# Gated graph attention and graph convolution layer with normalised residual output

A Trainium2 kernel in raw Bass, and a series of changes to it. Each change is traced through the code, then its result is given.

The kernel projects the node features into 16 row tiles `r_hi` and `r_lo`, each value split into two F16 parts. It then walks four blocks of 512 output rows, and each block accumulates 16 column tiles into the PSUM banks `att` and `gcn`. The Vector engine writes masked scores into `f_32`, the Scalar engine exponentiates them and casts them to `f_hi`, and the Vector engine stores the remainder in `f_lo`. The Tensor engine multiplies these parts and the adjacency tiles, while the gates, tanh and row normalisation of the preceding block run between the next block's pairs. Explicit semaphores order the work: `fh_done` and `fl_done` count pairs, `unit_used` frees slots, `sums_done` announces finished banks, and `dve_step` separates dependent Vector instructions.

## The inputs

The reference program's inputs, by name, type and shape:

~~~text
x: float32 [2048, 256]
adj: float32 [2048, 2048]
L0_gnn_W_sa: float32 [256, 256]
L0_gnn_a_sa: float32 [1, 512]
L0_gnn_W_gcnb: float32 [256, 256]
L0_gnn_b_gcnb: float32 [256]
L0_gnn_Wa: float32 [1, 512]
L0_gnn_ba: float32 [1]
L0_gnn_Wb: float32 [1, 512]
L0_gnn_bb: float32 [1]
~~~

## The kernel

This version passes the check below.

~~~python
from contextlib import ExitStack
import math
import concourse.bass as bass
from concourse import mybir
F32 = mybir.dt.float32
F16 = mybir.dt.float16
BF16 = mybir.dt.bfloat16
ALU = mybir.AluOpType
ACT = mybir.ActivationFunctionType
AX = mybir.AxisListType
MAXABS = bass.bass_isa.ReduceOp.absmax
MAX = bass.bass_isa.ReduceOp.max
P = 128
N = 2048
D = 256
KT = D // P
JT = N // P
IB = 512
NB = N // IB
IT = IB // P
GJ = 4
NG = JT // GJ
RC = 2 * D + 4
HC = D + 1
G0 = D + 2
GC = D + 2
ST = 8
SF = 8
LEAK = 0.01
EPS_SUM = 1e-5
EPS_VAR = 1e-5
S6_AFTER = 3
PRE_AT = (7, 10, 13)
PRE = 6
TAIL = 6
FSHIFT = 14 * math.log(2.0)
XTOP = 2.0 ** 14
RDOWN = 2.0 ** -21
BIG = 1e30
TINY = 1e-30
UNSCALE = 1.0 / (XTOP * XTOP * RDOWN)
def graph_layer(nc, xT, xrows, adjT, w_rhs, w_small, w_saT, a_cols, b_row, gate_bias, expo, out):
    with ExitStack() as ctx:
        def sb(name, shape, dt):
            return ctx.enter_context(nc.sbuf_tensor(name, shape, dt))
        def psum(name):
            return ctx.enter_context(nc.psum_tensor(name, [P, 512], F32))
        def sem(name):
            return ctx.enter_context(nc.semaphore(name))
        x_t = sb("x_t", [P, KT, N], F32)
        x_parts = sb("x_parts", [P, 2, KT * N], F16)
        x_hi, x_lo = x_parts[:, 0, :], x_parts[:, 1, :]
        w_f = sb("w_f", [P, KT, 2 * D], F32)
        w_hi = sb("w_hi", [P, KT, 2 * D], F16)
        w_lo = sb("w_lo", [P, KT, 2 * D], F16)
        w6 = sb("w6", [P, KT, 6], F32)
        wsat = sb("wsat", [P, KT, D], F32)
        acols = sb("acols", [P, KT, 2], F32)
        ones = sb("ones", [P, P], F32)
        vl_wide = sb("vl_wide", [P, KT, P], F32)
        peaks_x = sb("peaks_x", [P, NB], F32)
        peak_x = sb("peak_x", [P, 1], F32)
        peaks_w = sb("peaks_w", [P, 2], F32)
        peak_w = sb("peak_w", [P, 2], F32)
        top_x = sb("top_x", [P, 1], F32)
        top_w = sb("top_w", [P, 2], F32)
        inv_x = sb("inv_x", [P, 1], F32)
        inv_w = sb("inv_w", [P, 2], F32)
        scale_x = sb("scale_x", [P, 1], F32)
        scale_w = sb("scale_w", [P, 2], F32)
        w6_hi = sb("w6_hi", [P, KT, 6], F16)
        w6_lo = sb("w6_lo", [P, KT, 6], F16)
        unscale6 = sb("unscale6", [P, 1], F32)
        unscale = sb("unscale", [P, 1], F32)
        rscale = sb("rscale", [P, 1], F32)
        s6 = sb("s6", [P, JT, 6], F32)
        nsr = sb("nsr", [P, JT], F32)
        nsr_top = sb("nsr_top", [P, 1], F32)
        shift = sb("shift", [P, 1], F32)
        expo_f = sb("expo_f", [P, JT], F32)
        expo_q = sb("expo_q", [P, 1], F32)
        q = sb("q", [P, JT], F32)
        q_un = sb("q_un", [P, JT], F32)
        zc = sb("zc", [P, JT, 2], F32)
        zbias = sb("zbias", [P, 2], F32)
        bg = sb("bg", [P, D], F32)
        halfpow = sb("halfpow", [P, IT], F32)
        u_f = sb("u_f", [P, JT, 2], F32)
        sl_wide = sb("sl_wide", [P, N], F32)
        adj = sb("adj", [P, NB * JT * IB], F16)
        miss = sb("miss", [P, 2, GJ * IB], BF16)
        f_32 = sb("f_32", [P, SF, IB], F32)
        f_hi = sb("f_hi", [P, ST, IB], F16)
        f_lo = sb("f_lo", [P, ST, IB], F16)
        r_hi = sb("r_hi", [P, JT, RC], F16)
        r_lo = sb("r_lo", [P, JT, RC], F16)
        x_r = sb("x_r", [P, JT, D], F32)
        mix_a, mix_b, mix_c, th = (x_t[:, k, h * IT * D:(h + 1) * IT * D].rearrange("p (t d) -> p t d", t=IT)
                                   for k in range(KT) for h in range(2))
        late = x_parts[:].rearrange("p a b -> p (a b)").bitcast(F32)
        res = late[:, 0:IT * D].rearrange("p (t d) -> p t d", t=IT)
        att_s = late[:, IT * D:IT * (D + GC)].rearrange("p (t d) -> p t d", t=IT)
        gcn_s = late[:, IT * (D + GC):IT * (D + 2 * GC)].rearrange("p (t d) -> p t d", t=IT)
        z = sb("z", [P, IT, 2], F32)
        th_z = sb("th_z", [P, IT, 2], F32)
        gate = sb("gate", [P, IT, 2], F32)
        den = sb("den", [P, IT], F32)
        rden = sb("rden", [P, IT], F32)
        alpha = sb("alpha", [P, IT], F32)
        alpha2 = sb("alpha2", [P, IT], F32)
        beta = sb("beta", [P, IT], F32)
        stats = sb("stats", [P, IT, 6], F32)
        mean2 = sb("mean2", [P, IT], F32)
        spread = sb("spread", [P, IT], F32)
        diff = sb("diff", [P, IT], F32)
        diff2 = sb("diff2", [P, IT], F32)
        mean = sb("mean", [P, IT], F32)
        var_in = sb("var_in", [P, IT], F32)
        mv = sb("mv", [P, IT, 2], F32)
        var_eps = sb("var_eps", [P, IT], F32)
        rstd = sb("rstd", [P, IT], F32)
        nmr = sb("nmr", [P, IT], F32)
        att = [psum(f"att{i}") for i in range(IT)]
        gcn = [psum(f"gcn{i}") for i in range(IT)]
        v_loaded = sem("v_loaded")
        w_loaded = sem("w_loaded")
        misc_loaded = sem("misc_loaded")
        x_loaded = [sem(f"x_loaded{c}") for c in range(NB)]
        peak_parts = sem("peak_parts")
        rows_loaded = sem("rows_loaded")
        adj_dma = [sem(f"adj_dma{i}") for i in range(4)]
        adj_ready = sem("adj_ready")
        ones_set = sem("ones_set")
        v_done = sem("v_done")
        v_copied = sem("v_copied")
        vl_set = sem("vl_set")
        s6_done = sem("s6_done")
        s6_copied = sem("s6_copied")
        sl_done = sem("sl_done")
        sl_copied = sem("sl_copied")
        peak_w_done = sem("peak_w_done")
        peak_x_done = sem("peak_x_done")
        top_w_done = sem("top_w_done")
        top_x_done = sem("top_x_done")
        dve_step = sem("dve_step")
        scale_w_set = sem("scale_w_set")
        scale_x_set = sem("scale_x_set")
        w6_split = sem("w6_split")
        nsr_top_done = sem("nsr_top_done")
        shift_done = sem("shift_done")
        expo_set = sem("expo_set")
        q_done = sem("q_done")
        wh_done = sem("wh_done")
        w_split = sem("w_split")
        xh_done = sem("xh_done")
        xl_done = sem("xl_done")
        r_done = sem("r_done")
        rh_done = sem("rh_done")
        rl_done = sem("rl_done")
        r_cols = sem("r_cols")
        miss_set = sem("miss_set")
        relu_done = sem("relu_done")
        f32_done = sem("f32_done")
        fh_done = sem("fh_done")
        fl_done = sem("fl_done")
        sums_done = sem("sums_done")
        unit_used = sem("unit_used")
        att_out = sem("att_out")
        gcn_out = sem("gcn_out")
        z_set = sem("z_set")
        thz_done = sem("thz_done")
        gate_set = sem("gate_set")
        mixa_done = sem("mixa_done")
        mixc_done = sem("mixc_done")
        th_done = sem("th_done")
        var_set = sem("var_set")
        rstd_done = sem("rstd_done")
        norm_set = sem("norm_set")
        half_added = sem("half_added")
        mixb_done = sem("mixb_done")
        res_done = sem("res_done")
        stats_done = sem("stats_done")
        res_out = sem("res_out")
        stored = sem("stored")
        block = ctx.enter_context(nc.Block())
        x_hi3 = x_hi.rearrange("p (k i) -> p k i", k=KT)
        x_lo3 = x_lo.rearrange("p (k i) -> p k i", k=KT)
        r_banks = [*att, *gcn[2:]]
        def r_bank(t):
            return r_banks[t % len(r_banks)][:].rearrange("p (h d) -> p h d", h=2)
        def halves(r, t):
            return r[:, t, 0:2 * G0].rearrange("p (h d) -> p h d", h=2)[:, :, 0:D]
        def wait_sums(eng, b, it):
            if it == IT - 1 and not isinstance(b, int):
                eng.wait_ge(unit_used, b * JT + JT)
            else:
                eng.wait_ge(sums_done, b * (IT - 1) + it + 1)
        @block.sync
        def _(sp):
            sp.dma_start(wsat[:], w_saT).then_inc(v_loaded, 16)
            sp.dma_start(acols[:], a_cols).then_inc(v_loaded, 16)
            sp.dma_start(w6[:, :, 0:4], w_small).then_inc(v_loaded, 16)
            for c in range(NB):
                sp.dma_start(x_t[:, :, c * IB:(c + 1) * IB], xT[:, :, c * IB:(c + 1) * IB]).then_inc(x_loaded[c], 16)
                if c == 0:
                    sp.dma_start(w_f[:], w_rhs).then_inc(w_loaded, 16)
            sp.dma_start(zbias[:], gate_bias.partition_broadcast(P)).then_inc(misc_loaded, 16)
            sp.dma_start(bg[:], b_row.partition_broadcast(P)).then_inc(misc_loaded, 16)
            sp.dma_start(halfpow[:], expo.partition_broadcast(P)).then_inc(misc_loaded, 16)
            sp.wait_ge(adj_ready, NG)
            sp.dma_start(x_r[:], xrows).then_inc(rows_loaded, 16)
            with sp.Fori(0, NB - 1) as b:
                sp.wait_ge(res_out, b * IT + IT)
                sp.dma_start(out[:, bass.ds(b * IT, IT), :],
                             x_r[:, bass.ds(b * IT, IT), :]).then_inc(stored, 16)
            for m in range(JT - IT, JT):
                sp.wait_ge(res_out, m + 1)
                sp.dma_start(out[:, m, :], x_r[:, m, :]).then_inc(stored, 16)
            sp.wait_ge(stored, (NB - 1 + IT) * 16)
        @block.gpsimd
        def _(pool):
            def load_adj(n):
                pool.dma_start(adj[:, n * GJ * IB:(n + 1) * GJ * IB],
                               adjT[:, n * GJ * IB:(n + 1) * GJ * IB]).then_inc(adj_dma[n % 4], 16)
            def landed(n):
                pool.wait_ge(adj_dma[n % 4], 16 * (n // 4 + 1))
                pool.sem_inc(adj_ready, 1)
            pool.wait_ge(peak_w_done, 1)
            nc.gpsimd.partition_all_reduce(top_w[:], peak_w[:], P, MAXABS).then_inc(top_w_done, 1)
            pool.wait_ge(x_loaded[NB - 1], 16)
            load_adj(0)
            pool.wait_ge(peak_x_done, 1)
            nc.gpsimd.partition_all_reduce(top_x[:], peak_x[:], P, MAXABS).then_inc(top_x_done, 1)
            load_adj(1)
            landed(0)
            pool.wait_ge(nsr_top_done, 1)
            nc.gpsimd.partition_all_reduce(shift[:], nsr_top[:], P, MAX).then_inc(shift_done, 1)
            load_adj(2)
            load_adj(3)
            for n in range(4, NB * NG):
                load_adj(n)
                landed(n - 3)
            for n in range(NB * NG - 3, NB * NG):
                landed(n)
            pool.wait_ge(misc_loaded, 16 * 3)
            with pool.Fori(0, NB - 1) as b:
                pool.wait_ge(var_set, b + 1)
                nc.gpsimd.tensor_tensor(rstd[:], var_eps[:], halfpow[:], ALU.pow).then_inc(rstd_done, 1)
            for it in range(IT):
                pool.wait_ge(var_set, NB + it)
                nc.gpsimd.tensor_tensor(rstd[:, it:it + 1], var_eps[:, it:it + 1], halfpow[:, it:it + 1],
                                        ALU.pow).then_inc(rstd_done, 1)
        @block.scalar
        def _(act):
            def exp_f(p, h, jt):
                act.wait_ge(relu_done, 2 * p + h + 1)
                nc.scalar.activation(f_32[:, jt % SF, :], f_32[:, jt % SF, :], ACT.Exp,
                                     bias=expo_f[:, jt:jt + 1], scale=-(1.0 - LEAK)).then_inc(f32_done, 1)
            def cast_f(p, jt):
                act.wait_ge(f32_done, 2 * p + 2)
                if not isinstance(p, int) or 2 * p >= ST:
                    act.wait_ge(unit_used, 2 * p - ST + 2)
                nc.scalar.copy(f_hi[:, jt % ST:jt % ST + 2, :], f_32[:, jt % SF:jt % SF + 2, :])\
                  .then_inc(fh_done, 1)
            def pair(p, jt):
                exp_f(p, 0, jt)
                exp_f(p, 1, jt + 1)
                if not isinstance(p, int) or p >= 1:
                    cast_f(p - 1, (jt - 2) % JT)
            def sl_copy(c):
                act.wait_ge(sl_done, c + 1)
                nc.scalar.copy(sl_wide[:, c * IB:(c + 1) * IB], att[c][:]).then_inc(sl_copied, 1)
            def x_high(c):
                nc.scalar.activation(x_hi3[:, :, c * IB:(c + 1) * IB], x_t[:, :, c * IB:(c + 1) * IB], ACT.Copy,
                                     scale=scale_x[:]).then_inc(xh_done, 1)
            act.wait_ge(v_done, 1)
            nc.scalar.copy(w6[:, :, 4:6], gcn[0][:, 0:2 * KT].rearrange("p (k c) -> p k c", k=KT))\
              .then_inc(v_copied, 1)
            act.wait_ge(scale_w_set, 1)
            for k in range(KT):
                nc.scalar.activation(w_hi[:, k, :], w_f[:, k, :], ACT.Copy,
                                     scale=scale_w[:, 0:1]).then_inc(wh_done, 1)
            sl_copy(0)
            sl_copy(1)
            act.wait_ge(scale_x_set, 1)
            x_high(0)
            x_high(1)
            sl_copy(2)
            sl_copy(3)
            x_high(2)
            x_high(3)
            for t in range(JT):
                act.wait_ge(r_done, t + 1)
                nc.scalar.activation(halves(r_hi, t), r_bank(t), ACT.Copy, scale=RDOWN).then_inc(rh_done, 1)
                if t == S6_AFTER + 2:
                    act.wait_ge(expo_set, 1)
                    nc.scalar.activation(q[:], s6[:, :, 4], ACT.Exp, bias=expo_q[:], scale=-LEAK).then_inc(q_done, 1)
                if t in PRE_AT:
                    pair(PRE_AT.index(t), 2 * PRE_AT.index(t))
            for p in range(PRE // 2, JT // 2):
                pair(p, 2 * p)
                if p < IT + PRE // 2:
                    g = p - PRE // 2
                    act.wait_ge(rows_loaded, 16)
                    nc.scalar.activation(x_r[:, g * IT:(g + 1) * IT, :], x_r[:, g * IT:(g + 1) * IT, :],
                                         ACT.Copy, bias=0.5).then_inc(half_added, 1)
            def sums_copy(b):
                for it in range(IT):
                    wait_sums(act, b, it)
                    nc.scalar.copy(gcn_s[:, it, :], gcn[it][:, 0:GC]).then_inc(gcn_out, 1)
                    nc.scalar.copy(att_s[:, it, 0:HC], att[it][:, 0:HC]).then_inc(att_out, 1)
            def normalise(b):
                act.wait_ge(norm_set, b + 1)
                for it in range(IT):
                    nc.scalar.activation(x_r[:, bass.ds(b * IT + it, 1), :], res[:, it, :], ACT.Identity,
                                         scale=rstd[:, it:it + 1], bias=nmr[:, it:it + 1]).then_inc(res_out, 1)
            def tanh_gates(b):
                act.wait_ge(z_set, b + 1)
                nc.scalar.activation(th_z[:], z[:], ACT.Tanh, scale=0.5).then_inc(thz_done, 1)
            def gated_bias(it, gates):
                act.wait_ge(gate_set, gates)
                nc.scalar.activation(mix_a[:, it, :], bg[:], ACT.Copy,
                                     scale=gate[:, it, 1:2]).then_inc(mixa_done, 1)
            def tanh_mix(b, it):
                act.wait_ge(mixc_done, b * IT + it + 1)
                nc.scalar.activation(th[:, it, :], mix_c[:, it, :], ACT.Tanh, scale=0.5).then_inc(th_done, 1)
            act.wait_ge(misc_loaded, 16 * 3)
            with act.Fori(1, NB) as b:
                for h in range(JT // 2):
                    pair(b * (JT // 2) + h, 2 * h)
                    if h == 2:
                        sums_copy(b - 1)
                    if h == 3:
                        tanh_gates(b - 1)
                        gated_bias(0, b)
                        gated_bias(1, b)
                    if h == 4:
                        gated_bias(2, b)
                        gated_bias(3, b)
                        tanh_mix(b - 1, 0)
                    if h == 5:
                        tanh_mix(b - 1, 1)
                        tanh_mix(b - 1, 2)
                    if h == 6:
                        tanh_mix(b - 1, 3)
                    if h == 7:
                        normalise(b - 1)
            cast_f(NB * JT // 2 - 1, JT - 2)
            for it in range(IT):
                act.wait_ge(z_set, NB + it)
                nc.scalar.activation(th_z[:, it, :], z[:, it, :], ACT.Tanh, scale=0.5).then_inc(thz_done, 1)
                gated_bias(it, NB + it)
                tanh_mix(NB - 1, it)
        @block.vector
        def _(dve):
            chain = [0]
            def link(ins):
                chain[0] += 1
                ins.then_inc(dve_step, 1)
                dve.wait_ge(dve_step, chain[0])
            def missing(b, g):
                dve.wait_ge(adj_ready, b * NG + g + 1)
                nc.vector.tensor_scalar(miss[:, g % 2, :], adj[:, bass.ds((b * NG + g) * GJ * IB, GJ * IB)],
                                        0.0, BIG, ALU.is_equal, ALU.mult).then_inc(miss_set, 1)
            def masked_relu(n, b, jt):
                dve.wait_ge(miss_set, b * NG + jt // GJ + 1)
                nc.vector.scalar_tensor_tensor(
                    out=f_32[:, jt % SF, :], in0=sl_wide[:, bass.ds(b * IB, IB)], scalar=s6[:, jt, 5:6],
                    in1=miss[:, (jt // GJ) % 2, (jt % GJ) * IB:(jt % GJ + 1) * IB],
                    op0=ALU.add, op1=ALU.max).then_inc(relu_done, 1)
            def low_part(p, jt):
                dve.wait_ge(fh_done, p + 1)
                if not isinstance(p, int) or 2 * p >= ST:
                    dve.wait_ge(unit_used, 2 * p - ST + 2)
                nc.vector.tensor_tensor(f_lo[:, jt % ST:jt % ST + 2, :], f_32[:, jt % SF:jt % SF + 2, :],
                                        f_hi[:, jt % ST:jt % ST + 2, :], ALU.subtract).then_inc(fl_done, 1)
            def pair(p, b, jt):
                if jt % GJ == 0:
                    missing(b, jt // GJ)
                masked_relu(2 * p, b, jt)
                masked_relu(2 * p + 1, b, jt + 1)
                if not isinstance(p, int) or p >= 2:
                    low_part(p - 2, (jt - 4) % JT)
            def x_low(c):
                dve.wait_ge(xh_done, c + 1)
                nc.vector.scalar_tensor_tensor(
                    out=x_lo3[:, :, c * IB:(c + 1) * IB], in0=x_t[:, :, c * IB:(c + 1) * IB],
                    scalar=scale_x[:], in1=x_hi3[:, :, c * IB:(c + 1) * IB],
                    op0=ALU.mult, op1=ALU.subtract).then_inc(xl_done, 1)
            nc.vector.memset(ones[:], 1.0).then_inc(ones_set, 1)
            nc.vector.memset(r_hi[:, :, D:D + 2], 1.0).then_inc(r_cols, 1)
            dve.wait_ge(ones_set, 1)
            def peak_of_x(c):
                dve.wait_ge(x_loaded[c], 16)
                nc.vector.tensor_reduce(peaks_x[:, c:c + 1], x_t[:, :, c * IB:(c + 1) * IB], AX.XY, ALU.max,
                                        apply_absolute_value=True).then_inc(peak_parts, 1)
            peak_of_x(0)
            dve.wait_ge(v_copied, 1)
            for k in range(KT):
                nc.vector.tensor_scalar(vl_wide[:, k, :], ones[:], w6[:, k, 4:5], None,
                                        ALU.mult).then_inc(vl_set, 1)
            nc.vector.tensor_reduce(peaks_w[:, 1:2], w6[:], AX.XY, ALU.max, apply_absolute_value=True)
            dve.wait_ge(w_loaded, 16)
            link(nc.vector.tensor_reduce(peaks_w[:, 0:1], w_f[:], AX.XY, ALU.max, apply_absolute_value=True))
            nc.vector.tensor_tensor(peak_w[:, 0:1], peaks_w[:, 0:1], peaks_w[:, 1:2], ALU.max)
            nc.vector.tensor_scalar(peak_w[:, 1:2], peaks_w[:, 1:2], TINY, None, ALU.max).then_inc(peak_w_done, 1)
            peak_of_x(1)
            dve.wait_ge(top_w_done, 1)
            link(nc.vector.tensor_scalar(top_w[:, 0:1], top_w[:, 0:1], TINY, None, ALU.max))
            link(nc.vector.reciprocal(inv_w[:], top_w[:]))
            nc.vector.tensor_scalar(scale_w[:], inv_w[:], XTOP, None, ALU.mult).then_inc(scale_w_set, 1)
            peak_of_x(2)
            dve.wait_ge(scale_w_set, 1)
            link(nc.vector.tensor_scalar(w6_hi[:], w6[:], scale_w[:, 1:2], None, ALU.mult))
            nc.vector.scalar_tensor_tensor(out=w6_lo[:], in0=w6[:], scalar=scale_w[:, 1:2], in1=w6_hi[:],
                                           op0=ALU.mult, op1=ALU.subtract).then_inc(w6_split, 1)
            peak_of_x(3)
            dve.wait_ge(peak_parts, NB)
            link(nc.vector.tensor_reduce(peaks_x[:, 0:1], peaks_x[:], AX.X, ALU.max))
            nc.vector.tensor_scalar(peak_x[:], peaks_x[:, 0:1], TINY, None, ALU.max).then_inc(peak_x_done, 1)
            for k in range(KT):
                dve.wait_ge(wh_done, k + 1)
                nc.vector.scalar_tensor_tensor(out=w_lo[:, k, :], in0=w_f[:, k, :], scalar=scale_w[:, 0:1],
                                               in1=w_hi[:, k, :], op0=ALU.mult,
                                               op1=ALU.subtract).then_inc(w_split, 1)
            dve.wait_ge(top_x_done, 1)
            link(nc.vector.reciprocal(inv_x[:], top_x[:]))
            nc.vector.tensor_scalar(scale_x[:], inv_x[:], XTOP, None, ALU.mult).then_inc(scale_x_set, 1)
            nc.vector.tensor_scalar(unscale[:], top_x[:], top_w[:, 0:1], UNSCALE, ALU.mult, ALU.mult)
            nc.vector.tensor_scalar(unscale6[:], top_x[:], top_w[:, 1:2], 1.0 / (XTOP * XTOP), ALU.mult, ALU.mult)
            dve.wait_ge(scale_x_set, 1)
            link(nc.vector.tensor_scalar(rscale[:], scale_x[:], scale_w[:, 0:1], RDOWN, ALU.mult, ALU.mult))
            for c in range(NB):
                x_low(c)
            def small_columns():
                dve.wait_ge(s6_done, 1)
                nc.vector.tensor_scalar(s6[:], gcn[1][:, 0:JT * 6].rearrange("p (t c) -> p t c", t=JT),
                                        unscale6[:], None, ALU.mult).then_inc(s6_copied, 1)
                dve.wait_ge(s6_copied, 1)
                link(nc.vector.tensor_scalar(nsr[:], s6[:, :, 5], -LEAK, None, ALU.mult))
                nc.vector.tensor_reduce(nsr_top[:], nsr[:], AX.X, ALU.max).then_inc(nsr_top_done, 1)
                link(nc.vector.tensor_scalar(u_f[:], s6[:, :, 0:2], rscale[:], None, ALU.mult))
                link(nc.vector.tensor_copy(r_hi[:, :, G0 + D:G0 + D + 2], u_f[:]))
                nc.vector.tensor_tensor(r_lo[:, :, G0 + D:G0 + D + 2], u_f[:], r_hi[:, :, G0 + D:G0 + D + 2],
                                        ALU.subtract).then_inc(r_cols, 1)
                dve.wait_ge(misc_loaded, 16 * 3)
                for c in range(2):
                    nc.vector.tensor_scalar(zc[:, :, c], s6[:, :, 2 + c], zbias[:, c:c + 1], None, ALU.add)
            def exponents():
                dve.wait_ge(shift_done, 1)
                nc.vector.tensor_scalar(expo_q[:], shift[:], -FSHIFT, None, ALU.add)
                nc.vector.tensor_scalar(expo_f[:], nsr[:], shift[:], FSHIFT, ALU.subtract, ALU.add)\
                  .then_inc(expo_set, 1)
            dve.wait_ge(sl_copied, 1)
            for t in range(JT):
                dve.wait_ge(rh_done, t + 1)
                nc.vector.scalar_tensor_tensor(
                    out=halves(r_lo, t), in0=r_bank(t), scalar=RDOWN,
                    in1=halves(r_hi, t), op0=ALU.mult, op1=ALU.subtract).then_inc(rl_done, 1)
                if t == S6_AFTER:
                    small_columns()
                if t == S6_AFTER + 1:
                    exponents()
                if t in PRE_AT:
                    pair(PRE_AT.index(t), 0, 2 * PRE_AT.index(t))
            dve.wait_ge(q_done, 1)
            nc.vector.tensor_scalar(q_un[:], q[:], unscale[:], None, ALU.mult)
            for p in range(PRE // 2, JT // 2):
                pair(p, 0, 2 * p)
            base = chain[0]
            LINKS = 7
            def block_link(b, k, ins):
                ins.then_inc(dve_step, 1)
                dve.wait_ge(dve_step, base + b * LINKS + k + 1)
            def gates_in(b):
                dve.wait_ge(gcn_out, (b + 1) * IT + IT)
                nc.vector.scalar_tensor_tensor(out=z[:], in0=gcn_s[:, :, D:D + 2], scalar=unscale[:],
                                               in1=zc[:, bass.ds(b * IT, IT), :], op0=ALU.mult,
                                               op1=ALU.add).then_inc(z_set, 1)
                dve.wait_ge(att_out, (b + 1) * IT + IT)
                block_link(b, 0, nc.vector.tensor_tensor(den[:], att_s[:, :, D], q[:, bass.ds(b * IT, IT)],
                                                         ALU.mult))
                block_link(b, 1, nc.vector.tensor_scalar(den[:], den[:], EPS_SUM, None, ALU.add))
                block_link(b, 2, nc.vector.reciprocal(rden[:], den[:]))
                block_link(b, 3, nc.vector.tensor_tensor(alpha[:], rden[:], q_un[:, bass.ds(b * IT, IT)],
                                                         ALU.mult))
            def gates_out(b):
                dve.wait_ge(thz_done, b + 1)
                nc.vector.tensor_scalar(gate[:], th_z[:], 0.5, 0.5, ALU.mult, ALU.add).then_inc(gate_set, 1)
                dve.wait_ge(gate_set, b + 1)
                nc.vector.tensor_scalar(beta[:], gate[:, :, 1], unscale[:], None, ALU.mult)
                block_link(b, 4, nc.vector.tensor_tensor(alpha2[:], alpha[:], gate[:, :, 0], ALU.mult))
            def mix(b, it, gcn_in, att_in):
                dve.wait_ge(mixa_done, b * IT + it + 1)
                nc.vector.scalar_tensor_tensor(out=mix_b[:, it, :], in0=gcn_in, scalar=beta[:, it:it + 1],
                                               in1=mix_a[:, it, :], op0=ALU.mult,
                                               op1=ALU.add).then_inc(mixb_done, 1)
                dve.wait_ge(mixb_done, b * IT + it + 1)
                nc.vector.scalar_tensor_tensor(out=mix_c[:, it, :], in0=att_in, scalar=alpha2[:, it:it + 1],
                                               in1=mix_b[:, it, :], op0=ALU.mult,
                                               op1=ALU.add).then_inc(mixc_done, 1)
            def residual(b, it):
                dve.wait_ge(th_done, b * IT + it + 1)
                nc.vector.scalar_tensor_tensor(out=res[:, it, :], in0=th[:, it, :], scalar=0.5,
                                               in1=x_r[:, bass.ds(b * IT + it, 1), :], op0=ALU.mult,
                                               op1=ALU.add).then_inc(res_done, 1)
                dve.wait_ge(res_done, b * IT + it + 1)
                nc.vector.bn_stats(stats[:, it, :], res[:, it, :]).then_inc(stats_done, 1)
            def variance(b):
                dve.wait_ge(stats_done, b * IT + IT)
                nc.vector.tensor_tensor(mean2[:], stats[:, :, 1], stats[:, :, 4], ALU.add)
                nc.vector.tensor_tensor(spread[:], stats[:, :, 2], stats[:, :, 5], ALU.add)
                block_link(b, 5, nc.vector.tensor_tensor(diff[:], stats[:, :, 1], stats[:, :, 4], ALU.subtract))
                nc.vector.tensor_scalar(mean[:], mean2[:], 0.5, None, ALU.mult)
                nc.vector.tensor_scalar(var_in[:], spread[:], 1.0 / D, EPS_VAR, ALU.mult, ALU.add)
                block_link(b, 6, nc.vector.tensor_tensor(diff2[:], diff[:], diff[:], ALU.mult))
                nc.vector.scalar_tensor_tensor(out=var_eps[:], in0=diff2[:], scalar=0.25, in1=var_in[:],
                                               op0=ALU.mult, op1=ALU.add).then_inc(var_set, 1)
            def norm_bias(b):
                dve.wait_ge(rstd_done, b + 1)
                nc.vector.scalar_tensor_tensor(out=nmr[:], in0=mean[:], scalar=-1.0, in1=rstd[:], op0=ALU.mult,
                                               op1=ALU.mult).then_inc(norm_set, 1)
            dve.wait_ge(half_added, IT)
            dve.wait_ge(sl_copied, NB)
            with dve.Fori(1, NB) as b:
                for h in range(JT // 2):
                    pair(b * (JT // 2) + h, b, 2 * h)
                    if h == 3:
                        gates_in(b - 1)
                        gates_out(b - 1)
                    for it in {4: (0,), 5: (1, 2), 6: (3,)}.get(h, ()):
                        mix(b - 1, it, gcn_s[:, it, 0:D], att_s[:, it, 0:D])
                    for it in {5: (0,), 6: (1, 2), 7: (3,)}.get(h, ()):
                        residual(b - 1, it)
                    if h == 7:
                        variance(b - 1)
                        norm_bias(b - 1)
            low_part(NB * JT // 2 - 2, JT - 4)
            low_part(NB * JT // 2 - 1, JT - 2)
            chain[0] = base + (NB - 1) * LINKS
            def gates_of(it):
                m, one = (NB - 1) * IT + it, slice(it, it + 1)
                wait_sums(dve, NB - 1, it)
                nc.vector.scalar_tensor_tensor(out=z[:, it, :], in0=gcn[it][:, D:D + 2], scalar=unscale[:],
                                               in1=zc[:, m, :], op0=ALU.mult, op1=ALU.add).then_inc(z_set, 1)
                link(nc.vector.tensor_scalar(den[:, one], att[it][:, D:D + 1], q[:, m:m + 1], EPS_SUM, ALU.mult,
                                             ALU.add))
                link(nc.vector.reciprocal(rden[:, one], den[:, one]))
                dve.wait_ge(thz_done, NB + it)
                nc.vector.tensor_scalar(gate[:, it, :], th_z[:, it, :], 0.5, 0.5, ALU.mult,
                                        ALU.add).then_inc(gate_set, 1)
                dve.wait_ge(gate_set, NB + it)
                nc.vector.tensor_scalar(beta[:, one], gate[:, it, 1:2], unscale[:], None, ALU.mult)
                link(nc.vector.tensor_scalar(alpha2[:, one], rden[:, one], q_un[:, m:m + 1], gate[:, it, 0:1],
                                             ALU.mult, ALU.mult))
            def finish(it):
                m, one = (NB - 1) * IT + it, slice(it, it + 1)
                residual(NB - 1, it)
                dve.wait_ge(stats_done, m + 1)
                link(nc.vector.bn_aggr(mv[:, it, :], stats[:, it, :]))
                nc.vector.tensor_scalar(var_eps[:, one], mv[:, it, 1:2], EPS_VAR, None,
                                        ALU.add).then_inc(var_set, 1)
                dve.wait_ge(rstd_done, NB + it)
                nc.vector.tensor_scalar(x_r[:, m, :], res[:, it, :], mv[:, it, 0:1], rstd[:, one], ALU.subtract,
                                        ALU.mult).then_inc(res_out, 1)
            for it in range(IT):
                gates_of(it)
                mix(NB - 1, it, gcn[it][:, 0:D], att[it][:, 0:D])
                finish(it)
        @block.tensor
        def _(pe):
            pe.wait_ge(v_loaded, 16 * 3)
            for k in range(KT):
                for dk in range(KT):
                    ins = nc.tensor.matmul(gcn[0][:, 2 * k:2 * k + 2], wsat[:, dk, k * P:(k + 1) * P],
                                           acols[:, dk, :], start=(dk == 0), stop=(dk == KT - 1))
            ins.then_inc(v_done, 1)
            pe.wait_ge(vl_set, KT)
            for c in range(NB):
                pe.wait_ge(x_loaded[c], 16)
                for k in range(KT):
                    ins = nc.tensor.matmul(att[c][:], vl_wide[:, k, :], x_t[:, k, c * IB:(c + 1) * IB],
                                           start=(k == 0), stop=(k == KT - 1))
                ins.then_inc(sl_done, 1)
            def x_products(out_ap, t, w_high, w_lowp):
                for k in range(KT):
                    xs = slice(k * N + t * P, k * N + (t + 1) * P)
                    for i, (xx, ww) in enumerate(((x_hi, w_high), (x_hi, w_lowp), (x_lo, w_high))):
                        ins = nc.tensor.matmul(out_ap, xx[:, xs], ww[:, k, :],
                                               start=(k == 0 and i == 0), stop=(k == KT - 1 and i == 2))
                return ins
            pe.wait_ge(w_split, KT)
            for t in range(JT):
                if t >= len(r_banks):
                    pe.wait_ge(rl_done, t - len(r_banks) + 1)
                elif t < NB:
                    pe.wait_ge(sl_copied, t + 1)
                pe.wait_ge(xl_done, t // IT + 1)
                x_products(r_banks[t % len(r_banks)][:], t, w_hi, w_lo).then_inc(r_done, 1)
                if t == S6_AFTER:
                    pe.wait_ge(w6_split, 1)
                    pe.wait_ge(xl_done, NB)
                    for m in range(JT):
                        ins = x_products(gcn[1][:, 6 * m:6 * m + 6], m, w6_hi, w6_lo)
                    ins.then_inc(s6_done, 1)
            pe.wait_ge(r_cols, 2)
            pe.wait_ge(s6_copied, 1)
            pe.sem_inc(gcn_out, IT)
            pe.sem_inc(att_out, IT)
            last = NB - 1
            def adj_part(b, jt, it):
                a = adj[:, bass.ds((b * JT + jt) * IB + it * P, P)]
                if jt == 0:
                    pe.wait_ge(gcn_out, b * IT + it + 1)
                nc.tensor.matmul(gcn[it][:, 0:GC], a, r_hi[:, jt, G0:RC], start=(jt == 0), stop=False,
                                 skip_group_check=True)
                nc.tensor.matmul(gcn[it][:, 0:GC], a, r_lo[:, jt, G0:RC], start=False, stop=(jt == JT - 1),
                                 skip_group_check=True)
            def high_part(b, jt, it):
                f = f_hi[:, jt % ST, it * P:(it + 1) * P]
                if jt == 0:
                    pe.wait_ge(rl_done, JT - IT + it + 1)
                    pe.wait_ge(att_out, b * IT + it + 1)
                nc.tensor.matmul(att[it][:, 0:HC], f, r_hi[:, jt, 0:HC], start=(jt == 0), stop=False,
                                 skip_group_check=True)
                nc.tensor.matmul(att[it][:, 0:D], f, r_lo[:, jt, 0:D], start=False, stop=False,
                                 skip_group_check=True)
            def low_part(b, jt, it):
                ins = nc.tensor.matmul(att[it][:, 0:HC], f_lo[:, jt % ST, it * P:(it + 1) * P],
                                       r_hi[:, jt, 0:HC], start=False, stop=(jt == JT - 1),
                                       skip_group_check=True)
                if jt == JT - 1 and (it < IT - 1 or b is last):
                    ins.then_inc(sums_done, 1)
                return ins
            def unit(b, jt):
                pe.wait_ge(rl_done, max(jt + 1, JT - IT))
                if jt % GJ == 0:
                    pe.wait_ge(adj_ready, b * NG + jt // GJ + 1)
                if jt in (0, JT - 1):
                    for it in range(IT):
                        adj_part(b, jt, it)
                        if it == 0:
                            pe.wait_ge(fh_done, b * (JT // 2) + jt // 2 + 1)
                            pe.wait_ge(fl_done, b * (JT // 2) + jt // 2 + 1)
                        high_part(b, jt, it)
                        ins = low_part(b, jt, it)
                else:
                    for it in range(IT):
                        adj_part(b, jt, it)
                    pe.wait_ge(fh_done, b * (JT // 2) + jt // 2 + 1)
                    for it in range(IT):
                        high_part(b, jt, it)
                    pe.wait_ge(fl_done, b * (JT // 2) + jt // 2 + 1)
                    for it in range(IT):
                        ins = low_part(b, jt, it)
                return ins
            with pe.Fori(0, NB - 1) as b:
                for jt in range(JT):
                    unit(b, jt).then_inc(unit_used, 1)
            for jt in range(JT - TAIL):
                unit(last, jt).then_inc(unit_used, 1)
            pe.wait_ge(adj_ready, NB * NG)
            for it in range(IT):
                for jt in range(JT - TAIL, JT):
                    adj_part(last, jt, it)
                    if it == 0:
                        pe.wait_ge(fh_done, (last * JT + jt) // 2 + 1)
                    high_part(last, jt, it)
                    if it == 0:
                        pe.wait_ge(fl_done, (last * JT + jt) // 2 + 1)
                    low_part(last, jt, it)
def kernel(x, adj, L0_gnn_W_sa, L0_gnn_a_sa, L0_gnn_W_gcnb, L0_gnn_b_gcnb, L0_gnn_Wa, L0_gnn_ba, L0_gnn_Wb,
           L0_gnn_bb):
    import numpy as np
    import concourse.bacc as bacc
    from concourse.bass_utils import run_bass_kernel_spmd
    x, adj = np.asarray(x), np.asarray(adj)
    w_sa, w_g = np.asarray(L0_gnn_W_sa), np.asarray(L0_gnn_W_gcnb)
    a_sa, wa, wb = np.asarray(L0_gnn_a_sa)[0], np.asarray(L0_gnn_Wa)[0], np.asarray(L0_gnn_Wb)[0]
    def rows(m):
        return np.ascontiguousarray(m.reshape(-1, P, m.shape[-1]).transpose(1, 0, 2))
    arrays = {
        "in_xT": rows(np.ascontiguousarray(x.T)),
        "in_xrows": rows(x),
        "in_adjT": np.ascontiguousarray(
            adj.T.reshape(JT, P, NB, IB).transpose(1, 2, 0, 3).reshape(P, NB * JT * IB)),
        "in_w": rows(np.concatenate([w_sa, w_g], axis=1)),
        "in_w_small": rows(np.stack([wa[:D], wb[:D], wa[D:], wb[D:]], axis=1)),
        "in_w_saT": rows(np.ascontiguousarray(w_sa.T)),
        "in_a_cols": rows(np.stack([a_sa[:D], a_sa[D:]], axis=1)),
        "in_b_row": np.ascontiguousarray(np.asarray(L0_gnn_b_gcnb)),
        "in_gate_bias": np.concatenate([np.asarray(L0_gnn_ba), np.asarray(L0_gnn_bb)]),
        "in_exponent": np.full((IT,), -0.5, np.float32),
    }
    nc = bacc.Bacc("TRN2", target_bir_lowering=False, num_devices=1)
    args = [nc.dram_tensor(name, a.shape, mybir.dt.from_np(a.dtype), kind="ExternalInput").ap()
            for name, a in arrays.items()]
    out = nc.dram_tensor("out_dram", (P, JT, D), F32, kind="ExternalOutput").ap()
    graph_layer(nc, *args, out)
    r = run_bass_kernel_spmd(nc, [arrays], core_ids=[0])
    got = r.results[0]["out_dram"]
    return np.ascontiguousarray(got.transpose(1, 0, 2).reshape(N, D))
~~~

## The check

Each version is built for the chip and then run in the instruction-level simulator with its race detector on. The run must end, and the outputs must be finite and agree with the reference within bounds. A version can fail by a data race (a PSUM bank conflict among them), a semaphore race, a deadlock, NaN or inf, wrong values, a read of memory that it has not written, or a refusal by the build. The simulator fills memory that was never written with NaN and refuses most reads of bytes that still belong to an earlier tile.

## Change 1, to the kernel above

~~~diff
--- before.py
+++ after.py
@@ -30,8 +30,10 @@
 EPS_SUM = 1e-5
 EPS_VAR = 1e-5
 S6_AFTER = 3
-PRE_AT = (7, 10, 13)
-PRE = 6
+RELU_AT = (6, 9)
+CAST_AT = (7, 10)
+LOW_AT = (8, 11)
+PRE = len(RELU_AT)
 TAIL = 6
 FSHIFT = 14 * math.log(2.0)
 XTOP = 2.0 ** 14
@@ -197,12 +199,12 @@
                 eng.wait_ge(sums_done, b * (IT - 1) + it + 1)
         @block.sync
         def _(sp):
-            sp.dma_start(wsat[:], w_saT).then_inc(v_loaded, 16)
-            sp.dma_start(acols[:], a_cols).then_inc(v_loaded, 16)
-            sp.dma_start(w6[:, :, 0:4], w_small).then_inc(v_loaded, 16)
             for c in range(NB):
                 sp.dma_start(x_t[:, :, c * IB:(c + 1) * IB], xT[:, :, c * IB:(c + 1) * IB]).then_inc(x_loaded[c], 16)
                 if c == 0:
+                    sp.dma_start(wsat[:], w_saT).then_inc(v_loaded, 16)
+                    sp.dma_start(acols[:], a_cols).then_inc(v_loaded, 16)
+                    sp.dma_start(w6[:, :, 0:4], w_small).then_inc(v_loaded, 16)
                     sp.dma_start(w_f[:], w_rhs).then_inc(w_loaded, 16)
             sp.dma_start(zbias[:], gate_bias.partition_broadcast(P)).then_inc(misc_loaded, 16)
             sp.dma_start(bg[:], b_row.partition_broadcast(P)).then_inc(misc_loaded, 16)
@@ -265,7 +267,7 @@
             def pair(p, jt):
                 exp_f(p, 0, jt)
                 exp_f(p, 1, jt + 1)
-                if not isinstance(p, int) or p >= 1:
+                if not isinstance(p, int) or p > PRE:
                     cast_f(p - 1, (jt - 2) % JT)
             def sl_copy(c):
                 act.wait_ge(sl_done, c + 1)
@@ -295,12 +297,15 @@
                 if t == S6_AFTER + 2:
                     act.wait_ge(expo_set, 1)
                     nc.scalar.activation(q[:], s6[:, :, 4], ACT.Exp, bias=expo_q[:], scale=-LEAK).then_inc(q_done, 1)
-                if t in PRE_AT:
-                    pair(PRE_AT.index(t), 2 * PRE_AT.index(t))
-            for p in range(PRE // 2, JT // 2):
+                if t in RELU_AT:
+                    exp_f(RELU_AT.index(t), 0, 2 * RELU_AT.index(t))
+                    exp_f(RELU_AT.index(t), 1, 2 * RELU_AT.index(t) + 1)
+                if t in CAST_AT:
+                    cast_f(CAST_AT.index(t), 2 * CAST_AT.index(t))
+            for p in range(PRE, JT // 2):
                 pair(p, 2 * p)
-                if p < IT + PRE // 2:
-                    g = p - PRE // 2
+                if p < IT + PRE:
+                    g = p - PRE
                     act.wait_ge(rows_loaded, 16)
                     nc.scalar.activation(x_r[:, g * IT:(g + 1) * IT, :], x_r[:, g * IT:(g + 1) * IT, :],
                                          ACT.Copy, bias=0.5).then_inc(half_added, 1)
@@ -374,12 +379,14 @@
                     dve.wait_ge(unit_used, 2 * p - ST + 2)
                 nc.vector.tensor_tensor(f_lo[:, jt % ST:jt % ST + 2, :], f_32[:, jt % SF:jt % SF + 2, :],
                                         f_hi[:, jt % ST:jt % ST + 2, :], ALU.subtract).then_inc(fl_done, 1)
-            def pair(p, b, jt):
+            def relus(p, b, jt):
                 if jt % GJ == 0:
                     missing(b, jt // GJ)
                 masked_relu(2 * p, b, jt)
                 masked_relu(2 * p + 1, b, jt + 1)
-                if not isinstance(p, int) or p >= 2:
+            def pair(p, b, jt):
+                relus(p, b, jt)
+                if not isinstance(p, int) or p >= PRE + 2:
                     low_part(p - 2, (jt - 4) % JT)
             def x_low(c):
                 dve.wait_ge(xh_done, c + 1)
@@ -410,10 +417,6 @@
             link(nc.vector.reciprocal(inv_w[:], top_w[:]))
             nc.vector.tensor_scalar(scale_w[:], inv_w[:], XTOP, None, ALU.mult).then_inc(scale_w_set, 1)
             peak_of_x(2)
-            dve.wait_ge(scale_w_set, 1)
-            link(nc.vector.tensor_scalar(w6_hi[:], w6[:], scale_w[:, 1:2], None, ALU.mult))
-            nc.vector.scalar_tensor_tensor(out=w6_lo[:], in0=w6[:], scalar=scale_w[:, 1:2], in1=w6_hi[:],
-                                           op0=ALU.mult, op1=ALU.subtract).then_inc(w6_split, 1)
             peak_of_x(3)
             dve.wait_ge(peak_parts, NB)
             link(nc.vector.tensor_reduce(peaks_x[:, 0:1], peaks_x[:], AX.X, ALU.max))
@@ -423,6 +426,10 @@
                 nc.vector.scalar_tensor_tensor(out=w_lo[:, k, :], in0=w_f[:, k, :], scalar=scale_w[:, 0:1],
                                                in1=w_hi[:, k, :], op0=ALU.mult,
                                                op1=ALU.subtract).then_inc(w_split, 1)
+            dve.wait_ge(scale_w_set, 1)
+            link(nc.vector.tensor_scalar(w6_hi[:], w6[:], scale_w[:, 1:2], None, ALU.mult))
+            nc.vector.scalar_tensor_tensor(out=w6_lo[:], in0=w6[:], scalar=scale_w[:, 1:2], in1=w6_hi[:],
+                                           op0=ALU.mult, op1=ALU.subtract).then_inc(w6_split, 1)
             dve.wait_ge(top_x_done, 1)
             link(nc.vector.reciprocal(inv_x[:], top_x[:]))
             nc.vector.tensor_scalar(scale_x[:], inv_x[:], XTOP, None, ALU.mult).then_inc(scale_x_set, 1)
@@ -461,11 +468,13 @@
                     small_columns()
                 if t == S6_AFTER + 1:
                     exponents()
-                if t in PRE_AT:
-                    pair(PRE_AT.index(t), 0, 2 * PRE_AT.index(t))
+                if t in RELU_AT:
+                    relus(RELU_AT.index(t), 0, 2 * RELU_AT.index(t))
+                if t in LOW_AT:
+                    low_part(LOW_AT.index(t), 2 * LOW_AT.index(t))
             dve.wait_ge(q_done, 1)
             nc.vector.tensor_scalar(q_un[:], q[:], unscale[:], None, ALU.mult)
-            for p in range(PRE // 2, JT // 2):
+            for p in range(PRE, JT // 2):
                 pair(p, 0, 2 * p)
             base = chain[0]
             LINKS = 7
~~~

The change splits early pairs into `RELU_AT`, `CAST_AT` and `LOW_AT` steps, two pairs instead of three, and moves the small loads and the `w6` split later. Two things are to be checked: whether each pair gets one `cast_f` and one `low_part`, in the order the `fh_done` and `fl_done` waits count, and whether `w6_hi` and `w6_lo` are complete before the Tensor engine reads them.

On the Scalar engine `cast_f` takes pair 0 at t = 7 and pair 1 at t = 10. `PRE` is 2, so `pair(2)` fails `p > PRE` and casts nothing; `pair(3)` to `pair(7)` cast pairs 2 to 6, the `Fori` 7 to 30, the closing call 31. On the Vector engine `low_part` takes pair 0 at t = 8 and pair 1 at t = 11. `p >= PRE + 2` then gives pairs 2 to 5, the `Fori` 6 to 29, the closing calls 30 and 31. Each pair is cast once and in order, so a count of p + 1 on `fh_done` or `fl_done` stands for pair p.

`w6_hi` is written inside `link`, which awaits its `dve_step` before `w6_lo` is issued. Only `w6_lo` raises `w6_split`, and `pe.wait_ge(w6_split, 1)` precedes the small `x_products`, so both are complete. The `w_lo` loop now precedes the Vector wait on `scale_w_set`, but `wh_done` covers it: the Scalar engine raises that after its own wait on `scale_w_set`.

Verdict: it passes the check.

Result: the version passed the check.

## Change 2, on top of change 1

~~~diff
--- before.py
+++ after.py
@@ -417,6 +417,10 @@
             link(nc.vector.reciprocal(inv_w[:], top_w[:]))
             nc.vector.tensor_scalar(scale_w[:], inv_w[:], XTOP, None, ALU.mult).then_inc(scale_w_set, 1)
             peak_of_x(2)
+            dve.wait_ge(scale_w_set, 1)
+            link(nc.vector.tensor_scalar(w6_hi[:], w6[:], scale_w[:, 1:2], None, ALU.mult))
+            nc.vector.scalar_tensor_tensor(out=w6_lo[:], in0=w6[:], scalar=scale_w[:, 1:2], in1=w6_hi[:],
+                                           op0=ALU.mult, op1=ALU.subtract).then_inc(w6_split, 1)
             peak_of_x(3)
             dve.wait_ge(peak_parts, NB)
             link(nc.vector.tensor_reduce(peaks_x[:, 0:1], peaks_x[:], AX.X, ALU.max))
~~~

The change adds an earlier copy of the `w6_hi` and `w6_lo` split after `peak_of_x(2)` and keeps the later one, so `w6_split` is incremented twice. Two things are to be checked: whether the Tensor engine's waits before the small-column `x_products` order its reads after the last write of `w6_hi` and `w6_lo`, and whether every `dve_step` wait matches the increments issued before it.

`w6_split` now rises to 2, and `pe.wait_ge(w6_split, 1)` passes on the first split. The next line is `pe.wait_ge(xl_done, NB)`, a count of 4 raised by the four `x_low` calls. In Vector program order these stand behind the second split, with the linked `inv_x` and `rscale` steps awaited between. The Trainium skill's "PSUM — Partial Sum Buffer" states that the Vector queue is strict FIFO and that an increment attached to an engine instruction fires on its completion. A count of 4 therefore follows the second `w6_lo`, and the Tensor reads follow every write. Both splits read the same `w6` and `scale_w`, so they store the same values.

Each `link` raises `chain[0]` as it adds its increment, so its wait equals the increments issued so far. The added link is number 4, and the later ones shift with it. `base` is read after them and becomes 11. `block_link` counts seven per block from there, and the tail restarts at 11 + 21 = 32, which matches the increments made.

Verdict: it passes the check.

Result: the version passed the check.

## Change 3, on top of change 1

~~~diff
--- before.py
+++ after.py
@@ -267,7 +267,7 @@
             def pair(p, jt):
                 exp_f(p, 0, jt)
                 exp_f(p, 1, jt + 1)
-                if not isinstance(p, int) or p > PRE:
+                if not isinstance(p, int) or p >= 1:
                     cast_f(p - 1, (jt - 2) % JT)
             def sl_copy(c):
                 act.wait_ge(sl_done, c + 1)
~~~

In the Scalar engine's `pair`, the condition for calling `cast_f(p - 1, ...)` with an integer `p` becomes `p >= 1` instead of `p > PRE`. Two things are to be checked: whether each `fh_done` count awaited by `low_part` and `unit` stands for the cast of the pair then read, and whether every write of an `f_hi` slot is ordered against the reads of that slot.

The Scalar engine casts pair 0 at t = 7 and pair 1 at t = 10, taking `fh_done` to 2. After the row loop `pair(2)` meets `p >= 1` and calls `cast_f(1, 2)` again, taking `fh_done` to 3. From there `cast_f(p)` leaves p + 2, while `low_part(p)` and `unit` wait for p + 1. Every count from 3 on is reached one cast early.

The repeated cast rewrites `f_hi` slots 2 and 3. As 2p is 2, below `ST`, it skips the `unit_used` wait. The Tensor engine reads slot 2 in `high_part` of unit 2 of block 0 after `fh_done` of 2, met by the first cast; its `rl_done` waits reach back only to the Scalar work of t = 15, before the repeat. Write and read of `f_hi` race.

`low_part(2)` can also read slots 4 and 5 before their cast. Unit 2 is likely met first: its count stands since t = 10, while `low_part(2)` stands behind six more relus and needs the repeat itself. The repeat stores unchanged values, harmless alone on a chip; the early count is not.

Verdict: it fails with a data race.

Result: the version failed with a data race.

~~~text
RaceCondition: Single-core race (core 0)
READ(f_hi) without proper synchronization with prior op WRITE(f_hi) which is Activation instruction #37, but this READ is only synchronized with Activation instructions through #34.
Prior Instruction I-241 : ACT TensorCopy wait:S[f32_done]>=4 out=[dt.float16@f_hi_set+1024:[[4096, 128], [1, 1024]]] in=[dt.float32@f_32_set+1024:[[4096, 128], [1, 1024]]]  update:S[fh_done]++1
Current Instruction I-1529 :  PE Matmult wait:S[fh_done]>=R[PE_tmp_1526] out=[dt.float32@att0_set:[[512, 128], [1, 257]]] in=[dt.float16@r_hi_set+1032:[[8256, 128], [1, 257]], dt.float16@f_hi_set+1024:[[4096, 128], [1, 128]]] start_tensor_calc=False stop_tensor_calc=False tile_size=(128, 128) tile_position=(0, 0) 
~~~
